# Rescheduling the shared-expert stages (matmul in, tanh, silu, hidden) on PE, ACT and DVE inside the masked-attention phase of layer 1

A Trainium2 kernel in raw Bass, reviewed for correctness before it was run.

## The reference

~~~python
import numpy as np
import jax
import jax.numpy as jnp
def _softmax(x, axis=-1):
    return jax.nn.softmax(x, axis=axis)
def _gelu(x):
    return jax.nn.gelu(x, approximate=True)
def _silu(x):
    return jax.nn.silu(x)
def _sigmoid(x):
    return jax.nn.sigmoid(x)
def _layernorm(x, axis=-1, eps=1e-05):
    m = jnp.mean(x, axis=axis, keepdims=True)
    v = jnp.var(x, axis=axis, keepdims=True)
    return (x - m) / jnp.sqrt(v + eps)
def _scatter_add(tgt, idx, src, axis=0):
    return tgt.at[idx].add(src)
def _segment_sum(src, seg, n):
    return jax.ops.segment_sum(src, seg, n)
kernel_name = 'mk_xattn_ffn_d2_seqx_r8_625b05'
def setup_inputs(seed: int=0):
    np.random.seed(seed)
    _w = jnp.asarray
    def _rec_inputs():
        import jax
        import jax.numpy as jnp
        _rk = jax.random.key(seed)
        x = -0.0003929 + 0.9999 * jax.random.normal(jax.random.fold_in(_rk, 1), (32, 64, 256), jnp.float32)
        _lenS = 64 - jax.random.randint(jax.random.fold_in(_rk, 7), (32,), 0, max(1, 64 // 4) + 1, jnp.int32)
        _lenS2 = 64 - jax.random.randint(jax.random.fold_in(_rk, 8), (32,), 0, max(1, 64 // 4) + 1, jnp.int32)
        _ctx_2048P = jax.random.normal(jax.random.fold_in(_rk, 11), (32, 16, 256), jnp.float32)
        _ctx_2048c = jax.random.dirichlet(jax.random.fold_in(_rk, 511), 0.3 * jnp.ones((16,), jnp.float32), (32, 64))
        _ctx_2048t = jnp.einsum('bsk,bkd->bsd', _ctx_2048c, _ctx_2048P)
        _ctx_2048t = _ctx_2048t * jax.lax.rsqrt(jnp.mean(jnp.square(_ctx_2048t)) + 1e-12) * 0.953939
        ctx_2048 = 2.81802e-05 + 1.00001 * (_ctx_2048t + 0.3 * jax.random.normal(jax.random.fold_in(_rk, 611), (32, 64, 256), jnp.float32))
        _validS = jnp.arange(64)[None, :] < _lenS[:, None]
        _validS2 = jnp.arange(64)[None, :] < _lenS2[:, None]
        _causal = jnp.tril(jnp.ones((64, 64), dtype=bool))
        mask_BxS2_bk0 = jnp.logical_not(jnp.broadcast_to(_validS2[:, :], (32, 64)))
        return (x, ctx_2048, mask_BxS2_bk0)
    x, ctx_2048, mask_BxS2_bk0 = _rec_inputs()
    def _L0_xattn_setup():
        import jax, jax.numpy as jnp
        import numpy as np
        NUM_HEADS = 8
        def _proj(W, x):
            return jnp.einsum('oi,bin->bon', W, x)
        def _split_heads(x, h):
            B, D, N = x.shape
            return x.reshape(B, D, h, N // h).transpose(2, 0, 1, 3)
        def _mha(XQ, XK, XV, Wq, Wk, Wv, Wo):
            B, D, N = XQ.shape
            h = NUM_HEADS
            Nh = N // h
            q = _split_heads(_proj(Wq, XQ), h)
            k = _split_heads(_proj(Wk, XK), h)
            v = _split_heads(_proj(Wv, XV), h)
            scores = jnp.einsum('hbdn,hben->hbde', q, k) / jnp.sqrt(jnp.asarray(Nh, q.dtype))
            p = jax.nn.softmax(scores, axis=-1)
            out = jnp.einsum('hbde,hben->hbdn', p, v)
            attn_heads = out.transpose(1, 2, 0, 3).reshape(B, D, N)
            return _proj(Wo, XQ - attn_heads)
        key = jax.random.key(seed)
        ks = jax.random.split(key, 7)
        B, D, N = (16, 64, 256)
        sc = 1.0 / np.sqrt(D)
        return {'X_Query': jax.random.normal(ks[0], (B, D, N), jnp.float32), 'X_Key': jax.random.normal(ks[1], (B, D, N), jnp.float32), 'X_Value': jax.random.normal(ks[2], (B, D, N), jnp.float32), 'W_q': jax.random.normal(ks[3], (D, D), jnp.float32) * sc, 'W_k': jax.random.normal(ks[4], (D, D), jnp.float32) * sc, 'W_v': jax.random.normal(ks[5], (D, D), jnp.float32) * sc, 'W_o': jax.random.normal(ks[6], (D, D), jnp.float32) * sc}
    _L0_xattn_all = _L0_xattn_setup()
    _L0_xattn_in = {k: v for k, v in _L0_xattn_all.items() if k in ('W_q', 'W_k', 'W_v', 'W_o')}
    del _L0_xattn_all
    def _L0_ffn_setup():
        import jax, jax.numpy as jnp
        import numpy as np
        E, K, D, INTER, SH_INTER = (16, 2, 256, 176, 352)
        ROUTE_SCALE = 1.0
        def _moe_forward(x, gate_w, w1, b1, w2, b2, w3, b3, sw1, sb1, sw2, sb2, sw3, sb3):
            shape = x.shape
            xt = x.reshape(-1, shape[-1])
            T = xt.shape[0]
            probs = jax.nn.softmax((xt @ gate_w.T).astype(jnp.float32), axis=-1)
            topw, topi = jax.lax.top_k(probs, K)
            weights = (topw * ROUTE_SCALE).astype(x.dtype)
            cw = jnp.zeros((T, E), x.dtype).at[jnp.arange(T)[:, None], topi].add(weights)
            def step(acc, p):
                W1, B1, W2, B2, W3, B3, wcol = p
                h = jax.nn.silu(xt @ W1.T + B1) * (xt @ W3.T + B3)
                return (acc + wcol[:, None] * (h @ W2.T + B2), None)
            y, _ = jax.lax.scan(step, jnp.zeros_like(xt), (w1, b1, w2, b2, w3, b3, cw.T))
            z = jax.nn.silu(xt @ sw1.T + sb1) * (xt @ sw3.T + sb3) @ sw2.T + sb2
            return (y + z).reshape(shape)
        key = jax.random.key(seed)
        k = jax.random.split(key, 14)
        s = jnp.float32(0.02)
        return {'x': jax.random.normal(k[0], (2, 64, D), jnp.float32), 'gate_w': jax.random.normal(k[1], (E, D), jnp.float32) * s, 'w1': jax.random.normal(k[2], (E, INTER, D), jnp.float32) * s, 'b1': jax.random.normal(k[3], (E, INTER), jnp.float32) * s, 'w2': jax.random.normal(k[4], (E, D, INTER), jnp.float32) * s, 'b2': jax.random.normal(k[5], (E, D), jnp.float32) * s, 'w3': jax.random.normal(k[6], (E, INTER, D), jnp.float32) * s, 'b3': jax.random.normal(k[7], (E, INTER), jnp.float32) * s, 'sw1': jax.random.normal(k[8], (SH_INTER, D), jnp.float32) * s, 'sb1': jax.random.normal(k[9], (SH_INTER,), jnp.float32) * s, 'sw2': jax.random.normal(k[10], (D, SH_INTER), jnp.float32) * s, 'sb2': jax.random.normal(k[11], (D,), jnp.float32) * s, 'sw3': jax.random.normal(k[12], (SH_INTER, D), jnp.float32) * s, 'sb3': jax.random.normal(k[13], (SH_INTER,), jnp.float32) * s}
    _L0_ffn_all = _L0_ffn_setup()
    _L0_ffn_in = {k: v for k, v in _L0_ffn_all.items() if k in ('gate_w', 'w1', 'b1', 'w2', 'b2', 'w3', 'b3', 'sw1', 'sb1', 'sw2', 'sb2', 'sw3', 'sb3')}
    del _L0_ffn_all
    def _L1_xattn_setup():
        import jax, jax.numpy as jnp
        import numpy as np
        key = jax.random.key(seed)
        k1, k2, k3 = jax.random.split(key, 3)
        B, S, D, M = (8, 256, 256, 128)
        hidden_states = jax.random.normal(k1, (B, S, D), dtype=jnp.float32)
        memory_tokens = jax.random.normal(k2, (B, M, D), dtype=jnp.float32)
        memory_mask = jax.random.randint(k3, (B, M), 0, 2).astype(jnp.bool_)
        return {'hidden_states': hidden_states, 'memory_tokens': memory_tokens, 'memory_mask': memory_mask}
    _L1_xattn_all = _L1_xattn_setup()
    _L1_xattn_in = {k: v for k, v in _L1_xattn_all.items() if k in ()}
    del _L1_xattn_all
    def _L1_ffn_setup():
        import jax, jax.numpy as jnp
        import numpy as np
        HID = 256
        N_EXP = 32
        F_EXP = 96
        TOP_K = 6
        F_SH = 192
        B, S = (1, 128)
        key = jax.random.key(seed)
        ks = jax.random.split(key, 8)
        s = 0.02
        return {'hidden_states': jax.random.normal(ks[0], (B, S, HID), dtype=jnp.float32), 'gate_w': jax.random.normal(ks[1], (HID, N_EXP), dtype=jnp.float32) * s, 'wg': jax.random.normal(ks[2], (N_EXP, HID, F_EXP), dtype=jnp.float32) * s, 'wu': jax.random.normal(ks[3], (N_EXP, HID, F_EXP), dtype=jnp.float32) * s, 'wd': jax.random.normal(ks[4], (N_EXP, F_EXP, HID), dtype=jnp.float32) * s, 'sg': jax.random.normal(ks[5], (HID, F_SH), dtype=jnp.float32) * s, 'su': jax.random.normal(ks[6], (HID, F_SH), dtype=jnp.float32) * s, 'sd': jax.random.normal(ks[7], (F_SH, HID), dtype=jnp.float32) * s}
    _L1_ffn_all = _L1_ffn_setup()
    _L1_ffn_in = {k: v for k, v in _L1_ffn_all.items() if k in ('gate_w', 'wg', 'wu', 'wd', 'sg', 'su', 'sd')}
    del _L1_ffn_all
    return {'x': x, 'ctx_2048': ctx_2048, 'mask_BxS2_bk0': mask_BxS2_bk0, 'L0_xattn_W_q': _L0_xattn_in['W_q'], 'L0_xattn_W_k': _L0_xattn_in['W_k'], 'L0_xattn_W_v': _L0_xattn_in['W_v'], 'L0_xattn_W_o': _L0_xattn_in['W_o'], 'L0_ffn_gate_w': _L0_ffn_in['gate_w'], 'L0_ffn_w1': _L0_ffn_in['w1'], 'L0_ffn_b1': _L0_ffn_in['b1'], 'L0_ffn_w2': _L0_ffn_in['w2'], 'L0_ffn_b2': _L0_ffn_in['b2'], 'L0_ffn_w3': _L0_ffn_in['w3'], 'L0_ffn_b3': _L0_ffn_in['b3'], 'L0_ffn_sw1': _L0_ffn_in['sw1'], 'L0_ffn_sb1': _L0_ffn_in['sb1'], 'L0_ffn_sw2': _L0_ffn_in['sw2'], 'L0_ffn_sb2': _L0_ffn_in['sb2'], 'L0_ffn_sw3': _L0_ffn_in['sw3'], 'L0_ffn_sb3': _L0_ffn_in['sb3'], 'L1_ffn_gate_w': _L1_ffn_in['gate_w'], 'L1_ffn_wg': _L1_ffn_in['wg'], 'L1_ffn_wu': _L1_ffn_in['wu'], 'L1_ffn_wd': _L1_ffn_in['wd'], 'L1_ffn_sg': _L1_ffn_in['sg'], 'L1_ffn_su': _L1_ffn_in['su'], 'L1_ffn_sd': _L1_ffn_in['sd']}
def reference(x, ctx_2048, mask_BxS2_bk0, L0_xattn_W_q, L0_xattn_W_k, L0_xattn_W_v, L0_xattn_W_o, L0_ffn_gate_w, L0_ffn_w1, L0_ffn_b1, L0_ffn_w2, L0_ffn_b2, L0_ffn_w3, L0_ffn_b3, L0_ffn_sw1, L0_ffn_sb1, L0_ffn_sw2, L0_ffn_sb2, L0_ffn_sw3, L0_ffn_sb3, L1_ffn_gate_w, L1_ffn_wg, L1_ffn_wu, L1_ffn_wd, L1_ffn_sg, L1_ffn_su, L1_ffn_sd):
    import jax
    import jax.numpy as jnp
    def _L0_xattn_ref(X_Query, X_Key, X_Value, W_q, W_k, W_v, W_o):
        import jax, jax.numpy as jnp
        import numpy as np
        NUM_HEADS = 8
        def _proj(W, x):
            return jnp.einsum('oi,bin->bon', W, x)
        def _split_heads(x, h):
            B, D, N = x.shape
            return x.reshape(B, D, h, N // h).transpose(2, 0, 1, 3)
        def _mha(XQ, XK, XV, Wq, Wk, Wv, Wo):
            B, D, N = XQ.shape
            h = NUM_HEADS
            Nh = N // h
            q = _split_heads(_proj(Wq, XQ), h)
            k = _split_heads(_proj(Wk, XK), h)
            v = _split_heads(_proj(Wv, XV), h)
            scores = jnp.einsum('hbdn,hben->hbde', q, k) / jnp.sqrt(jnp.asarray(Nh, q.dtype))
            p = jax.nn.softmax(scores, axis=-1)
            out = jnp.einsum('hbde,hben->hbdn', p, v)
            attn_heads = out.transpose(1, 2, 0, 3).reshape(B, D, N)
            return _proj(Wo, XQ - attn_heads)
        return _mha(X_Query, X_Key, X_Value, W_q, W_k, W_v, W_o)
    def _L0_ffn_ref(x, gate_w, w1, b1, w2, b2, w3, b3, sw1, sb1, sw2, sb2, sw3, sb3):
        import jax, jax.numpy as jnp
        import numpy as np
        E, K, D, INTER, SH_INTER = (16, 2, 256, 176, 352)
        ROUTE_SCALE = 1.0
        def _moe_forward(x, gate_w, w1, b1, w2, b2, w3, b3, sw1, sb1, sw2, sb2, sw3, sb3):
            shape = x.shape
            xt = x.reshape(-1, shape[-1])
            T = xt.shape[0]
            probs = jax.nn.softmax((xt @ gate_w.T).astype(jnp.float32), axis=-1)
            topw, topi = jax.lax.top_k(probs, K)
            weights = (topw * ROUTE_SCALE).astype(x.dtype)
            cw = jnp.zeros((T, E), x.dtype).at[jnp.arange(T)[:, None], topi].add(weights)
            def step(acc, p):
                W1, B1, W2, B2, W3, B3, wcol = p
                h = jax.nn.silu(xt @ W1.T + B1) * (xt @ W3.T + B3)
                return (acc + wcol[:, None] * (h @ W2.T + B2), None)
            y, _ = jax.lax.scan(step, jnp.zeros_like(xt), (w1, b1, w2, b2, w3, b3, cw.T))
            z = jax.nn.silu(xt @ sw1.T + sb1) * (xt @ sw3.T + sb3) @ sw2.T + sb2
            return (y + z).reshape(shape)
        return _moe_forward(x, gate_w, w1, b1, w2, b2, w3, b3, sw1, sb1, sw2, sb2, sw3, sb3)
    def _L1_xattn_ref(hidden_states, memory_tokens, memory_mask):
        import jax, jax.numpy as jnp
        import numpy as np
        B, S, D = hidden_states.shape
        scale = 1.0 / jnp.sqrt(jnp.asarray(D, hidden_states.dtype))
        scores = jnp.einsum('bsd,bmd->bsm', hidden_states, memory_tokens) * scale
        neg_inf = jnp.asarray(-1e+30, scores.dtype)
        scores = jnp.where(memory_mask[:, None, :], scores, neg_inf)
        attn = jax.nn.softmax(scores, axis=-1)
        readout = jnp.einsum('bsm,bmd->bsd', attn, memory_tokens)
        valid_b = jnp.any(memory_mask, axis=-1)
        out = jnp.where(valid_b[:, None, None], readout, jnp.zeros_like(readout))
        return out
    def _L1_ffn_ref(hidden_states, gate_w, wg, wu, wd, sg, su, sd):
        import jax, jax.numpy as jnp
        import numpy as np
        HID = 256
        N_EXP = 32
        F_EXP = 96
        TOP_K = 6
        F_SH = 192
        B, S = (1, 128)
        orig_shape = hidden_states.shape
        x = hidden_states.reshape(-1, HID)
        scores = jax.nn.sigmoid(x @ gate_w)
        topk_w, topk_i = jax.lax.top_k(scores, TOP_K)
        topk_w = topk_w / (jnp.sum(topk_w, axis=-1, keepdims=True) + 1e-20)
        combine = jnp.sum(jax.nn.one_hot(topk_i, N_EXP, dtype=topk_w.dtype) * topk_w[..., None], axis=1)
        g = jnp.einsum('td,edf->tef', x, wg)
        u = jnp.einsum('td,edf->tef', x, wu)
        act = jax.nn.silu(g) * u
        routed = jnp.einsum('tef,efd,te->td', act, wd, combine)
        routed = routed.reshape(orig_shape)
        shared = jax.nn.silu(hidden_states @ sg) * (hidden_states @ su) @ sd
        return routed + shared
    x = x + _L0_xattn_ref(_layernorm(x, axis=-1), ctx_2048, ctx_2048, L0_xattn_W_q, L0_xattn_W_k, L0_xattn_W_v, L0_xattn_W_o)
    x = x + _L0_ffn_ref(_layernorm(x, axis=-1), L0_ffn_gate_w, L0_ffn_w1, L0_ffn_b1, L0_ffn_w2, L0_ffn_b2, L0_ffn_w3, L0_ffn_b3, L0_ffn_sw1, L0_ffn_sb1, L0_ffn_sw2, L0_ffn_sb2, L0_ffn_sw3, L0_ffn_sb3)
    x = x + _L1_xattn_ref(_layernorm(x, axis=-1), ctx_2048, mask_BxS2_bk0)
    x = x + _L1_ffn_ref(_layernorm(x, axis=-1), L1_ffn_gate_w, L1_ffn_wg, L1_ffn_wu, L1_ffn_wd, L1_ffn_sg, L1_ffn_su, L1_ffn_sd)
    return x
_drawn_inputs = setup_inputs
def setup_inputs(seed=0):
    import zlib
    import numpy as np
    out = dict(_drawn_inputs(seed))
    spreads = {}
    factors = {'L0_ffn_gate_w': 8.0,
     'L0_ffn_w1': 8.0,
     'L0_ffn_b1': 8.0,
     'L0_ffn_w2': 8.0,
     'L0_ffn_b2': 8.0,
     'L0_ffn_w3': 8.0,
     'L0_ffn_b3': 8.0,
     'L0_ffn_sw1': 4.486,
     'L0_ffn_sb1': 8.0,
     'L0_ffn_sw2': 4.414,
     'L0_ffn_sb2': 4.354,
     'L0_ffn_sw3': 4.417,
     'L0_ffn_sb3': 8.0,
     'L1_ffn_gate_w': 8.0,
     'L1_ffn_wg': 8.0,
     'L1_ffn_wu': 8.0,
     'L1_ffn_wd': 8.0,
     'L1_ffn_sg': 6.37,
     'L1_ffn_su': 6.221,
     'L1_ffn_sd': 6.206}
    for name, (base, spread) in spreads.items():
        noise = np.random.default_rng([zlib.crc32(name.encode()), seed]).standard_normal(out[name].shape)
        drawn = base * np.exp(spread * noise) if base else spread * noise
        out[name] = jnp.asarray(drawn.astype(out[name].dtype))
    for name, factor in factors.items():
        out[name] = (out[name] * factor).astype(out[name].dtype)
    return out
~~~

## The kernel before

This version passed the check below.

Parts that the change does not touch are left out, as marked.

~~~python
import concourse.bass as bass
from concourse import mybir
from contextlib import ExitStack
F32 = mybir.dt.float32
BF16 = mybir.dt.bfloat16
U32 = mybir.dt.uint32
I32 = mybir.dt.int32
U8 = mybir.dt.uint8
ALU = mybir.AluOpType
ACT = mybir.ActivationFunctionType
AX_X = mybir.AxisListType.X
P = 128
B, S, D = 32, 64, 256
TOKENS = B * S
NT = TOKENS // P
DC = D // P
HEADS, HD = 8, 32
HC = HEADS // DC
EPS = 1e-5
DEST = D
WEIGHT = D + 1
ROW = D + 2
LIST = TOKENS + P
RING = 8
TAB_PAD = 8
# ... lines 26 to 35 left out
LAYERS = [
# ... lines 37 to 70 left out
class Phase:
    def __init__(self, nc):
        self.nc, self.taken = nc, []
    def take(self, name):
        self.taken.append(self.nc.alloc_semaphore(name))
# ... lines 76 to 80 left out
def program(nc, a, out):
    ctx = ExitStack()
    with ctx:
        def sb(name, shape, dt=F32):
            return ctx.enter_context(nc.sbuf_tensor(name, shape, dt))
        def sem(name):
            return nc.alloc_semaphore(name)
# ... lines 88 to 111 left out
        m.bank = [ctx.enter_context(nc.psum_tensor(f"bank{i}", [P, 512], F32)) for i in range(6)]
        m.pair = ctx.enter_context(nc.psum_tensor("banks6_7", [P, 2, 512], F32))
        m.lists = [nc.dram_tensor(f"lists{l.n}", (l.list_rows, ROW), F32, kind="Internal").ap() for l in LAYERS]
        m.res = [nc.dram_tensor(f"results{l.n}", (l.out_rows, D), F32, kind="Internal").ap() for l in LAYERS]
# ... lines 116 to 121 left out
        with nc.sbuf_tensor("bias_in", [P, 16 * 352], F32) as m.bias_in:
# ... lines 123 to 155 left out
def setup(nc, m, a):
    ctx = ExitStack()
    with ctx:
# ... lines 159 to 163 left out
        it = ctx.enter_context(nc.sbuf_tensor("iota_tmp", [P, 6 * 32 + 1], I32))
# ... lines 165 to 213 left out
Q, H = 0, 1
class Norms:
    def __init__(self, nc, ctx, m, name, h_lag):
        sb = lambda n, shape: ctx.enter_context(nc.sbuf_tensor(f"{name}_{n}", [P, 2] + shape, F32))
# ... lines 218 to 227 left out
    def sides(self, u, j):
        return [side for side in (Q, H) if exists(self.tile(u, j, side)[0], NT)]
# ... lines 230 to 232 left out
def norm_mean(nc, dve, m, n, u, j):
    for side in n.sides(u, j):
        dve.wait_ge(n.s_stats[side], n.tile(u, j, side)[0] + 1)
        hold(dve, m)
        nc.vector.bn_aggr(n.mv[:, j % 2, side, :], n.stats[:, j % 2, side, :]).then_inc(n.s_mv[side], 1)
def norm_var(nc, dve, m, n, u, j):
    for side in n.sides(u, j):
        dve.wait_ge(n.s_mv[side], n.tile(u, j, side)[0] + 1)
    if n.sides(u, j):
        nc.vector.tensor_scalar(n.var[:, j % 2, :], n.mv[:, j % 2, :, 1], EPS, None, ALU.add).then_inc(n.s_var, 1)
def norm_rstd(nc, pool, m, n, u, j):
# ... lines 244 to 246 left out
    for side in n.sides(u, j):
        wait_reuse(pool, n.s_out[side], n.tile(u, j, side)[0], 2)
# ... lines 249 to 255 left out
def norm_apply(nc, act, m, n, u, j, side, x, readers):
    t, b = n.tile(u, j, side)
# ... lines 258 to 265 left out
class Router:
    def __init__(self, nc, ctx, m, l, bank):
        e, k = l.experts, l.top
        name = f"route{l.n}"
        sb = lambda n, shape, dt=F32: ctx.enter_context(nc.sbuf_tensor(f"{name}_{n}", [P, 2] + shape, dt))
# ... lines 271 to 276 left out
        self.cwT = ctx.enter_context(nc.sbuf_tensor(f"{name}_weightsT", [17, 2, P], F32))
# ... lines 278 to 282 left out
        self.cum = ctx.enter_context(nc.sbuf_tensor(f"{name}_chosen_before", [P, e], BF16))
# ... lines 284 to 297 left out
        tb = lambda n, shape, dt=F32: ctx.enter_context(nc.sbuf_tensor(f"{name}_{n}", shape, dt))
# ... lines 299 to 459 left out
TABLE_STEPS = 11
# ... lines 461 to 494 left out
class Shared:
    def __init__(self, nc, ctx, m, l):
# ... lines 497 to 500 left out
        self.act = ctx.enter_context(nc.sbuf_tensor(f"{name}_tanh", [P, 2, self.chunks, P], F32))
        self.hid = ctx.enter_context(nc.sbuf_tensor(f"{name}_hidden", [P, 2, self.chunks, P], F32))
# ... lines 503 to 505 left out
        if l.bias:
            self.biased = ctx.enter_context(nc.sbuf_tensor(f"{name}_gates", [P, 2, self.chunks, P], F32))
    def places(self, bank):
        return bank[0:self.l.shared[0][1], 0:self.chunks * P].rearrange("p (c n) -> p c n", c=self.chunks)
def shared_pe_in(nc, pe, m, s, r, t, b):
    wait_reuse(pe, s.s_hid, t, 1, s.groups)
    wait_reuse(pe, s.s_x, t, 1)
# ... lines 513 to 517 left out
    last.then_inc(s.s_gu, 1)
def shared_act(nc, act, m, s, t, b):
    act.wait_ge(s.s_gu, t + 1)
    wait_reuse(act, s.s_hid, t, 2, s.groups)
# ... lines 522 to 527 left out
    else:
        fs = s.l.shared[0][1]
        nc.scalar.activation(s.act[0:fs, b, :, :], s.places(s.gates), ACT.Tanh, scale=0.5).then_inc(s.s_act, 1)
def shared_dve_silu(nc, dve, m, s, t, b):
    dve.wait_ge(s.s_act, t + 1)
    rows = slice(0, P if s.l.bias else s.l.shared[0][1])
    gates = s.biased[:, b, :, :] if s.l.bias else s.places(s.gates)
    nc.vector.scalar_tensor_tensor(s.act[rows, b, :, :], s.act[rows, b, :, :], 1.0, gates, ALU.add, ALU.mult).then_inc(s.s_silu, 1)
def shared_dve_hidden(nc, dve, m, s, t, b):
    wait_reuse(dve, s.s_z, t, 2)
    dve.wait_ge(s.s_silu, t + 1)
# ... lines 539 to 563 left out
def attend_heads(nc, m, a):
    l = LAYERS[0]
    ctx = ExitStack()
    with ctx:
        def sb(name, shape, dt=F32):
            return ctx.enter_context(nc.sbuf_tensor(name, shape, dt))
# ... lines 570 to 575 left out
        r = Router(nc, ctx, m, l, h_ps)
        sh = Shared(nc, ctx, m, l)
        qT = sb("qT", [P, 2, DC, 2, S])
        kB = sb("kB", [P, 2, DC, 2, HC, S])
# ... lines 580 to 592 left out
        BH = P // HC
        small = small_loads(m, a)
        m.small_count = len(small)
        with nc.Block() as block:
            @block.tensor
            def _(pe):
# ... lines 599 to 642 left out
                def step(u, j):
# ... lines 644 to 660 left out
                    if exists(t4, NT):
                        shared_pe_out(nc, pe, m, sh, r, t4, b4)
                    if exists(t, NT):
                        scores(t, b)
                    if exists(t3, NT):
                        router_pe_rank(nc, pe, m, r, t3, b3)
                        shared_pe_in(nc, pe, m, sh, r, t3, b3)
                    if exists(t3, NT):
                        router_pe_weights(nc, pe, m, r, t3, b3)
# ... lines 670 to 675 left out
            def _(act):
# ... lines 677 to 701 left out
                def apply(u, j, side, readers):
                    if side in n.sides(u, j):
                        norm_apply(nc, act, m, n, u, j, side, token_rows(m, n.tile(u, j, side)[0]), readers)
                def step(u, j):
# ... lines 706 to 709 left out
                    if exists(t4, NT):
                        router_act_weights(nc, act, m, r, sh.s_z, t4, b4)
                        if isinstance(t4, int) and t4 == 0:
                            act.wait_ge(s_halved, 1)
                        shared_act(nc, act, m, sh, t4, b4)
                    if exists(t1, NT):
                        keep_probsT(t1, b1)
                    if exists(t3, NT):
                        first_small(act, m, t3)
                        router_act_hT(nc, act, m, r, sh.s_gu, t3, b3)
                    if exists(t, NT):
                        keep_qk(t, b)
# ... lines 722 to 750 left out
            def _(dve):
# ... lines 752 to 773 left out
                def step(u, j):
# ... lines 775 to 785 left out
                    if exists(t4, NT):
                        shared_dve_silu(nc, dve, m, sh, t4, b4)
                    if exists(t2, NT):
                        dve.wait_ge(s_x1, t2 + 1)
# ... lines 790 to 792 left out
                    if exists(t4, NT):
                        shared_dve_hidden(nc, dve, m, sh, t4, b4)
                    norm_shift(nc, dve, m, n, u, j)
                    if exists(t3, NT):
# ... lines 797 to 813 left out
                    if exists(t4, NT):
                        shared_dve_add(nc, dve, m, sh, t4)
                    if exists(t3, NT):
                        router_dve_weights0(nc, dve, m, r, t3, b3, u3, 1)
# ... lines 818 to 823 left out
                def halve():
# ... lines 825 to 827 left out
                    v.tensor_scalar(m.sw_out[1][:, :, :], m.sw_out[1][:, :, :], 0.5, None, ALU.mult).then_inc(s_halved, 1)
                v.memset(sh.act[:, :, :, :], 0.0)
                v.memset(sh.biased[:, :, :, :], 0.0)
                v.memset(n.mv[:, :, :, :], 1.0)
                for op in (v.memset(kB[:, :, :, :, :, :], 0.0), v.memset(vB[:, :, :, :, :], 0.0)):
# ... lines 833 to 863 left out
def experts(nc, m, l):
    ctx = ExitStack()
    with ctx:
        def sb(name, shape, dt=F32):
            return ctx.enter_context(nc.sbuf_tensor(f"moe{l.n}_{name}", shape, dt))
# ... lines 869 to 874 left out
        xT, hT = sb("rowsT", [P, 2, DC, P]), sb("hiddenT", [fc, 2, kc, P])
        gu, sil, hid = sb("gate_up", [P, 2, 2 * f]), sb("silu", [P, 2, f]), sb("hidden", [P, 2, f])
        s_in, s_out = [sem(f"rows_in{i}") for i in range(RING)], [sem(f"rows_out{i}") for i in range(RING)]
        s_xT_ps, s_xT, s_gu_ps, s_gu = sem("rowsT_ps"), sem("rowsT_sb"), sem("gate_up_ps"), sem("gate_up_sb")
# ... lines 879 to 881 left out
        with nc.Block() as block:
# ... lines 883 to 982 left out
            def _(dve):
                v = nc.vector
                def add_bias(t, k, e):
                    dve.wait_ge(s_gu_ps, t + 1)
                    wait_reuse(dve, s_hid, t, 2)
                    v.tensor_tensor(gu[:, k % 2, :], gu_ps[k % 2][:, 0:2 * f], m.bias_in[:, bass.ds(e * (2 * f), 2 * f)], ALU.add).then_inc(s_gu, 1)
                def hidden(t, k):
                    dve.wait_ge(s_sil, t + 1)
                    wait_reuse(dve, s_hT_ps, t, 2)
                    up = gu[:, k % 2, f:2 * f] if l.bias else gu_ps[k % 2][:, f:2 * f]
                    v.tensor_tensor(hid[:, k % 2, :], up, sil[:, k % 2, :], ALU.mult).then_inc(s_hid, 1)
                def keep_places(t, k, r):
                    dve.wait_ge(s_in[k], (r + 1) * 16)
                    if not isinstance(t, int) or t >= RING:
                        dve.wait_ge(s_out[k], r * 16)
                    v.tensor_copy(dest[:, k, :], rows[:, k, DEST:DEST + 1].bitcast(I32)).then_inc(s_dest, 1)
                def keep_hiddenT(t, k):
                    dve.wait_ge(s_hT_ps, t + 1)
                    wait_reuse(dve, s_y_ps, t, 2)
                    v.tensor_copy(hT[:, k % 2, :, :], hT_ps[k % 2][0:fc, 0:kc * P].rearrange("p (c n) -> p c n", c=kc)).then_inc(s_hT, 1)
                def scale(t, k, r):
                    dve.wait_ge(s_y_ps, t + 1)
                    if not isinstance(t, int) or t >= RING:
                        dve.wait_ge(s_out[k], r * 16)
                    v.tensor_scalar(y[:, k, :], y_ps[k % 2][:, 0:D], rows[:, k, WEIGHT:ROW], None, ALU.mult).then_inc(s_y, 1)
                def step(u, j, e=None):
                    p1, q1, _r = tile_of(u, j, -1, RING)
                    p2, q2, r2 = tile_of(u, j, -2, RING)
                    p3, q3, r3 = tile_of(u, j, -3, RING)
                    if exists(p1, n) and l.bias:
                        add_bias(p1, q1, e[0])
                    if exists(p2, n):
                        keep_hiddenT(p2, q2)
                        keep_places(p2, q2, r2)
                    if exists(p1, n):
                        hidden(p1, q1)
                    if exists(p3, n) and not l.bias:
                        scale(p3, q3, r3)
                if l.bias:
                    dve.wait_ge(m.sem_weights[l.n], weights_count(l))
                    pipeline(dve, step, n, RING, 0, 3,
                             lambda i, count: table_values(nc, m, mybir.EngineType.DVE, 0, i - 1, count, l.experts - 1))
                else:
                    pipeline(dve, step, n, RING, 0, 3)
            @block.gpsimd
            def _(pool):
                def send(u, j):
                    t, k, _r = tile_of(u, j, 0, RING)
                    if not exists(t, n):
                        return
                    pool.wait_ge(s_y, t + 1)
                    pool.wait_ge(s_dest, t + 1)
                    hold(pool, m)
                    pool.indirect_dma_start(m.res[l.n][:, :], bass.IndirectOffsetOnAxis(ap=dest[:, k, :].bitcast(U32), axis=0),
                                            y[:, k, :], None, bounds_check=l.out_rows - 1, oob_is_err=False).then_inc(s_out[k], 16)
                pipeline(pool, send, n, RING, 0, 0)
                for k in range(RING):
                    pool.wait_ge(s_out[k], 16 * (n // RING))
def attend_masked(nc, m, a):
    l0, l = LAYERS
    ctx = ExitStack()
    with ctx:
        def sb(name, shape, dt=F32):
            return ctx.enter_context(nc.sbuf_tensor("masked_" + name, shape, dt))
        def sem(name):
            return m.phase.take("masked_" + name)
        qT_ps, kT_ps, s_ps, pT_ps, o_ps, h_ps = m.bank
        n = Norms(nc, ctx, m, "norm1", 1)
        r = Router(nc, ctx, m, l, h_ps)
        sh = Shared(nc, ctx, m, l)
        res = sb("results", [P, 2, l0.top * D])
        qT, kT, pT = sb("qT", [P, 2, D]), sb("kT", [P, 2, D]), sb("probsT", [P, 2, P])
        sm, pr = sb("scores", [P, 2, S]), sb("probs", [P, 2, P])
        negmax, sums, rec = sb("neg_row_max", [P, 2, 1]), sb("row_sum", [P, 2, 1]), sb("recip", [P, 2, 1])
        keep, fill, valid = sb("keep", [P, NT, S]), sb("fill", [P, NT, S]), sb("valid", [P, NT])
        ctxt, val = sb("context", [P, 2, D]), sb("values", [P, 2, D])
        s_ctx, s_val = [sem("context_even"), sem("context_odd")], [sem("values_even"), sem("values_odd")]
        s_init, s_mask = sem("zeroed"), sem("mask_steps")
        s_res = [sem("results_even"), sem("results_odd")]
        s_add, s_sum = sem("first_added"), sem("all_added")
        s_qT, s_qT_sb, s_kT_sb, s_sc, s_sm, s_filled, s_max, s_exp = (
            sem("qT_ps"), sem("qT_sb"), sem("kT_sb"), sem("scores_ps"), sem("scores_sb"), sem("scores_filled"), sem("row_max"), sem("probs_done"))
        s_rec, s_valid, s_pT, s_pT_sb, s_o, s_x = sem("recip_done"), sem("scale_done"), sem("probsT_ps"), sem("probsT_sb"), sem("out_ps"), sem("x_done")
        with nc.Block() as block:
            @block.sync
            def _(sp):
                def load_results(t, b):
                    wait_reuse(sp, s_sum, t, 2)
                    sp.dma_start(res[:, b, :], m.res[0][bass.ds(t * (P * l0.top), P * l0.top), :].rearrange("(p k) d -> p (k d)", k=l0.top)).then_inc(s_res[b], 16)
                def load_context(t, b):
                    wait_reuse(sp, s_qT, t, 2)
                    sp.dma_start(ctxt[:, b, :], a["ctx"][bass.ds(t * P, P), :]).then_inc(s_ctx[b], 16)
                def load_values(t, b):
                    wait_reuse(sp, s_o, t, 2)
                    sp.dma_start(val[:, b, :], a["ctx"][bass.ds(t * P, P), :]).then_inc(s_val[b], 16)
                def step(u, j):
                    t0, b0, _u = tile_of(u, j, 2)
                    t, b, _u = tile_of(u, j, 1)
                    t1, b1, _u = tile_of(u, j, 0)
                    if exists(t0, NT):
                        load_results(t0, b0)
                    if exists(t, NT):
                        load_context(t, b)
                    if exists(t1, NT):
                        load_values(t1, b1)
                        load_experts(sp, m, a, l, t1)
                pipeline(sp, step, NT, 2, 2, 0)
            @block.tensor
            def _(pe):
                mm = nc.tensor.matmul
                def turn(t, b, u):
                    pe.wait_ge(s_ctx[b], u * 16 + 16)
                    pe.wait_ge(n.s_out[Q], t + 1)
                    wait_reuse(pe, s_qT_sb, t, 1)
                    wait_reuse(pe, s_kT_sb, t, 1)
                    for c in range(DC):
                        nc.tensor.transpose(qT_ps[:, c * P:(c + 1) * P], n.out[Q][:, b, c * P:(c + 1) * P], m.ident[:, :])
                        last = nc.tensor.transpose(kT_ps[:, c * P:(c + 1) * P], ctxt[:, b, c * P:(c + 1) * P], m.ident[:, :])
                    last.then_inc(s_qT, 1)
                def scores(t, b):
                    pe.wait_ge(s_qT_sb, t + 1)
                    pe.wait_ge(s_kT_sb, t + 1)
                    wait_reuse(pe, s_sm, t, 1)
                    for batch in range(2):
                        rows = slice(64 * batch, 64 * batch + 64)
                        for c in range(DC):
                            cols = slice(c * P + 64 * batch, c * P + 64 * batch + 64)
                            last = mm(s_ps[rows, 0:S], qT[:, b, cols], kT[:, b, cols], start=(c == 0), stop=(c == DC - 1))
                    last.then_inc(s_sc, 1)
                def turn_probs(t, b):
                    pe.wait_ge(s_exp, t + 1)
                    wait_reuse(pe, s_pT_sb, t, 1)
                    nc.tensor.transpose(pT_ps[:, 0:P], pr[:, b, :], m.ident[:, :]).then_inc(s_pT, 1)
                def attend(t, b, u):
                    pe.wait_ge(s_val[b], u * 16 + 16)
                    pe.wait_ge(s_pT_sb, t + 1)
                    wait_reuse(pe, s_x, t, 1)
                    mm(o_ps[:, 0:D], pT[:, b, :], val[:, b, :], start=True, stop=True).then_inc(s_o, 1)
                def step(u, j):
                    t, b, u0 = tile_of(u, j, 0)
                    t1, b1, u1 = tile_of(u, j, -1)
                    t2, b2, _u = tile_of(u, j, -2)
                    t3, b3, _u = tile_of(u, j, -3)
                    if exists(t, NT):
                        turn(t, b, u0)
                    if exists(t3, NT):
                        shared_pe_in(nc, pe, m, sh, r, t3, b3)
                    if exists(t, NT):
                        scores(t, b)
                    if exists(t1, NT):
                        turn_probs(t1, b1)
                    if exists(t2, NT):
                        router_pe_transpose(nc, pe, m, r, n.out[H], n.s_out[H], t2, b2)
                    if exists(t1, NT):
                        attend(t1, b1, u1)
                    if exists(t2, NT):
                        router_pe_logits(nc, pe, m, r, t2, b2)
                    if exists(t3, NT):
                        shared_pe_out(nc, pe, m, sh, r, t3, b3)
                    if exists(t2, NT):
                        router_pe_rank(nc, pe, m, r, t2, b2)
                pe.wait_ge(s_init, 1)
                pipeline(pe, step, NT, 2, 0, 3)
                router_pe_tables(nc, pe, m, r)
            @block.scalar
            def _(act):
                copy = lambda o, i: nc.scalar.activation(o, i, ACT.Copy)
                def keep_qT(t, b):
                    act.wait_ge(s_qT, t + 1)
                    wait_reuse(act, s_sc, t, 2)
                    copy(qT[:, b, :], qT_ps[:, 0:D]).then_inc(s_qT_sb, 1)
                def exps(t, b):
                    act.wait_ge(s_max, t + 1)
                    wait_reuse(act, s_pT, t, 2)
                    wait_reuse(act, s_valid, t, 2)
                    for batch in range(2):
                        rows = slice(64 * batch, 64 * batch + 64)
                        last = nc.scalar.activation(pr[rows, b, 64 * batch:64 * batch + 64], sm[rows, b, :], ACT.Exp,
                                                    bias=negmax[rows, b, :], accum_out=sums[rows, b, :])
                    last.then_inc(s_exp, 1)
                def keep_kT(t, b):
                    wait_reuse(act, s_sc, t, 2)
                    copy(kT[:, b, :], kT_ps[:, 0:D]).then_inc(s_kT_sb, 1)
                def keep_pT(t, b):
                    act.wait_ge(s_pT, t + 1)
                    wait_reuse(act, s_o, t, 2)
                    copy(pT[:, b, :], pT_ps[:, 0:P]).then_inc(s_pT_sb, 1)
                def apply(u, j, side, readers):
                    if side in n.sides(u, j):
                        norm_apply(nc, act, m, n, u, j, side, token_rows(m, n.tile(u, j, side)[0]), readers)
                def step(u, j):
                    t, b, _u = tile_of(u, j, 0)
                    t1, b1, _u = tile_of(u, j, -1)
                    t2, b2, u2 = tile_of(u, j, -2)
                    t3, b3, _u = tile_of(u, j, -3)
                    if exists(t, NT):
                        keep_qT(t, b)
                        keep_kT(t, b)
                    if exists(t1, NT):
                        keep_pT(t1, b1)
                    if exists(t2, NT):
                        router_act_hT(nc, act, m, r, sh.s_gu, t2, b2)
                    if exists(t3, NT):
                        shared_act(nc, act, m, sh, t3, b3)
                    if exists(t, NT):
                        exps(t, b)
                    if exists(t2, NT):
                        router_act_rows(nc, act, m, r, n.out[H], t2, b2, u2)
                        router_act_exps(nc, act, m, r, t2, b2)
                    apply(u, j, Q, [s_qT])
                    apply(u, j, H, [r.s_hT_ps, r.s_rows])
                act.wait_ge(s_init, 1)
                pipeline(act, step, NT, 2, 1, 3)
            @block.gpsimd
            def _(pool):
                def step(u, j):
                    t3, b3, _u = tile_of(u, j, -3)
                    half = l.top // 2
                    if exists(t3, NT):
                        router_pool_send(nc, pool, m, r, t3, b3, range(half))
                    norm_rstd(nc, pool, m, n, u, j)
                    if exists(t3, NT):
                        router_pool_send(nc, pool, m, r, t3, b3, range(half, l.top))
                pipeline(pool, step, NT, 2, 1, 3)
                for b in range(2):
                    pool.wait_ge(r.s_sent[b], 16 * l.top * NT // 2)
            @block.vector
            def _(dve):
                v = nc.vector
                def add_first(t, b, u):
                    dve.wait_ge(s_res[b], u * 16 + 16)
                    v.tensor_tensor(token_rows(m, t), token_rows(m, t), res[:, b, 0:D], ALU.add).then_inc(s_add, 1)
                def add_second(t, b):
                    dve.wait_ge(s_add, t + 1)
                    v.tensor_tensor(token_rows(m, t), token_rows(m, t), res[:, b, D:2 * D], ALU.add).then_inc(s_sum, 1)
                def scale_scores(t, b):
                    dve.wait_ge(s_sc, t + 1)
                    wait_reuse(dve, s_exp, t, 2)
                    v.scalar_tensor_tensor(sm[:, b, :], s_ps[:, 0:S], float(D) ** -0.5, keep[:, bass.ds(t, 1), :].rearrange("p o s -> p (o s)"),
                                           ALU.mult, ALU.mult).then_inc(s_sm, 1)
                def fill_scores(t, b):
                    dve.wait_ge(s_sm, t + 1)
                    v.tensor_tensor(sm[:, b, :], sm[:, b, :], fill[:, bass.ds(t, 1), :].rearrange("p o s -> p (o s)"), ALU.add).then_inc(s_filled, 1)
                def max_scores(t, b):
                    dve.wait_ge(s_filled, t + 1)
                    v.tensor_reduce(negmax[:, b, :], sm[:, b, :], AX_X, ALU.max, negate=True).then_inc(s_max, 1)
                def recip_sums(t, b):
                    dve.wait_ge(s_exp, t + 1)
                    v.reciprocal(rec[:, b, :], sums[:, b, :]).then_inc(s_rec, 1)
                def drop_masked(t, b):
                    dve.wait_ge(s_rec, t + 1)
                    v.tensor_tensor(rec[:, b, :], rec[:, b, :], valid[:, bass.ds(t, 1)], ALU.mult).then_inc(s_valid, 1)
                def residual(t, b):
                    dve.wait_ge(s_valid, t + 1)
                    dve.wait_ge(s_o, t + 1)
                    v.scalar_tensor_tensor(token_rows(m, t), o_ps[:, 0:D], rec[:, b, :], token_rows(m, t), ALU.mult, ALU.add).then_inc(s_x, 1)
                def step(u, j):
                    t0, b0, u0 = tile_of(u, j, 1)
                    t, b, _u = tile_of(u, j, 0)
                    t1, b1, _u = tile_of(u, j, -1)
                    t2, b2, u2 = tile_of(u, j, -2)
                    t3, b3, _u = tile_of(u, j, -3)
                    t4, b4, _u = tile_of(u, j, -4)
                    following, now, before, routed, hidden, added = (exists(k, NT) for k in (t0, t, t1, t2, t3, t4))
                    if added:
                        shared_dve_add(nc, dve, m, sh, t4)
                    if following:
                        add_first(t0, b0, u0)
                    if before:
                        recip_sums(t1, b1)
                    if following:
                        add_second(t0, b0)
                    if before:
                        drop_masked(t1, b1)
                    if now:
                        scale_scores(t, b)
                    if following:
                        dve.wait_ge(s_sum, t0 + 1)
                        norm_stats(nc, dve, m, n, u, j, Q, token_rows(m, t0))
                    if now:
                        fill_scores(t, b)
                    if before:
                        residual(t1, b1)
                    if now:
                        max_scores(t, b)
                    if routed:
                        router_dve_logits(nc, dve, m, r, t2, b2)
                    if hidden:
                        shared_dve_silu(nc, dve, m, sh, t3, b3)
                    if before:
                        dve.wait_ge(s_x, t1 + 1)
                        norm_stats(nc, dve, m, n, u, j, H, token_rows(m, t1))
                    if routed:
                        router_dve_top(nc, dve, m, r, t2, b2)
                    if hidden:
                        shared_dve_hidden(nc, dve, m, sh, t3, b3)
                    norm_mean(nc, dve, m, n, u, j)
                    if routed:
                        router_dve_index(nc, dve, m, r, t2, b2)
                    norm_var(nc, dve, m, n, u, j)
                    if routed:
                        router_dve_onehot(nc, dve, m, r, t2, b2)
                        router_dve_dest(nc, dve, m, r, t2, b2, u2)
                        router_dve_chosen(nc, dve, m, r, t2, b2)
                        router_dve_weights1(nc, dve, m, r, t2, b2, u2, 0)
                    norm_shift(nc, dve, m, n, u, j)
                    if routed:
                        router_dve_weights1(nc, dve, m, r, t2, b2, u2, 1)
                        router_dve_place(nc, dve, m, r, t2, b2)
                        router_dve_weights1(nc, dve, m, r, t2, b2, u2, 2)
                        router_dve_place_of_choice(nc, dve, m, r, t2, b2)
                        router_dve_weights1(nc, dve, m, r, t2, b2, u2, 3)
                    if routed:
                        router_dve_weights1(nc, dve, m, r, t2, b2, u2, 4)
                        router_dve_slot(nc, dve, m, r, t2, b2, u2)
                    if routed:
                        router_dve_weights1(nc, dve, m, r, t2, b2, u2, 5)
                v.memset(n.mv[:, :, :, :], 1.0)
                v.memset(pr[:, :, :], 0.0).then_inc(s_init, 1)
                v.tensor_scalar(keep[:, :, :], m.mask8[:, :, :], 1.0, None, ALU.mult).then_inc(s_mask, 1)
                dve.wait_ge(s_mask, 1)
                v.tensor_scalar(fill[:, :, :], keep[:, :, :], -1.0, 1e30, ALU.add, ALU.mult)
                v.tensor_reduce(valid[:, :], keep[:, :, :], AX_X, ALU.max).then_inc(s_mask, 1)
                dve.wait_ge(s_mask, 2)
                v.memset(r.cum[:, :], 0.0).then_inc(r.s_cum, 1)
                pipeline(dve, step, NT, 2, 1, 4)
                router_dve_tables(nc, dve, m, r)
def finish(nc, m, out):
    l = LAYERS[1]
    ctx = ExitStack()
    with ctx:
        def sem(name):
            return m.phase.take("finish_" + name)
        res = ctx.enter_context(nc.sbuf_tensor("finish_results", [P, 2, l.top * D], F32))
        part = ctx.enter_context(nc.sbuf_tensor("finish_sums", [P, 2, 3 * D], F32))
        s_res = [sem("results_even"), sem("results_odd")]
        s_a, s_b, s_c, s_d = sem("six_to_three"), sem("three_to_two"), sem("two_to_one"), sem("summed")
        s_out = sem("stored")
        with nc.Block() as block:
            @block.sync
            def _(sp):
                def load(u, j):
                    t, b, _u = tile_of(u, j, 0)
                    if not exists(t, NT):
                        return
                    wait_reuse(sp, s_a, t, 2)
                    sp.dma_start(res[:, b, :], m.res[1][bass.ds(t * (P * l.top), P * l.top), :].rearrange("(p k) d -> p (k d)", k=l.top)).then_inc(s_res[b], 16)
                pipeline(sp, load, NT, 2, 0, 0)
            @block.vector
            def _(dve):
                v = nc.vector
                def step(u, j):
                    t, b, r = tile_of(u, j, 0)
                    if not exists(t, NT):
                        return
                    xt = m.x[:, bass.ds(t, 1), :].rearrange("p o n -> p (o n)")
                    dve.wait_ge(s_res[b], r * 16 + 16)
                    v.tensor_tensor(part[:, b, :], res[:, b, 0:3 * D], res[:, b, 3 * D:6 * D], ALU.add).then_inc(s_a, 1)
                    dve.wait_ge(s_a, t + 1)
                    v.tensor_tensor(xt, xt, part[:, b, 0:D], ALU.add).then_inc(s_b, 1)
                    v.tensor_tensor(part[:, b, D:2 * D], part[:, b, D:2 * D], part[:, b, 2 * D:3 * D], ALU.add).then_inc(s_c, 1)
                    dve.wait_ge(s_b, t + 1)
                    dve.wait_ge(s_c, t + 1)
                    v.tensor_tensor(xt, xt, part[:, b, D:2 * D], ALU.add).then_inc(s_d, 1)
                pipeline(dve, step, NT, 2, 0, 0)
            @block.scalar
            def _(act):
                with act.Fori(0, NT) as t:
                    act.wait_ge(s_d, t + 1)
                    act.dma_start(out.rearrange("(t p) d -> p t d", p=P)[:, bass.ds(t, 1), :], m.x[:, bass.ds(t, 1), :]).then_inc(s_out, 16)
                act.wait_ge(s_out, 16 * NT)
def kernel(**inputs):
    import numpy as np
    import concourse.bacc as bacc
    from concourse.bass_utils import run_bass_kernel_spmd as run
    i = {k: np.asarray(v) for k, v in inputs.items()}
    lay = np.ascontiguousarray
    arrays = {
        "x": lay(i["x"].reshape(TOKENS, D)),
        "ctx": lay(i["ctx_2048"].reshape(TOKENS, D)),
        "mask": lay(i["mask_BxS2_bk0"]),
        "w_att": lay(np.concatenate([i[f"L0_xattn_W_{w}"].T for w in "qkvo"], 1)),
        "gate0": lay(i["L0_ffn_gate_w"].T),
        "w13": lay(np.concatenate([i["L0_ffn_w1"], i["L0_ffn_w3"]], 1).transpose(2, 0, 1).reshape(D, -1)),
        "b13": lay(np.concatenate([i["L0_ffn_b1"], i["L0_ffn_b3"]], 1).reshape(-1)),
        "w2": lay(i["L0_ffn_w2"].transpose(2, 0, 1).reshape(176, -1)),
        "b2aug": lay(np.concatenate([i["L0_ffn_b2"], i["L0_ffn_sb2"][None]], 0)),
        "sw13": lay(np.concatenate([i["L0_ffn_sw1"], i["L0_ffn_sw3"]], 0).T),
        "sb13": lay(np.stack([i["L0_ffn_sb1"], i["L0_ffn_sb3"]], 1)),
        "sw2": lay(i["L0_ffn_sw2"].T),
        "gate1": lay(i["L1_ffn_gate_w"]),
        "wgu": lay(np.concatenate([i["L1_ffn_wg"], i["L1_ffn_wu"]], 2).transpose(1, 0, 2).reshape(D, -1)),
        "wd": lay(i["L1_ffn_wd"].transpose(1, 0, 2).reshape(96, -1)),
        "sgu": lay(np.concatenate([i["L1_ffn_sg"], i["L1_ffn_su"]], 1)),
        "sd": lay(i["L1_ffn_sd"]),
    }
    nc = bacc.Bacc("TRN2", target_bir_lowering=False, num_devices=1)
    a = {k: nc.dram_tensor(f"in_{k}", v.shape, mybir.dt.from_np(v.dtype), kind="ExternalInput").ap()
         for k, v in arrays.items()}
    out = nc.dram_tensor("out_x", (TOKENS, D), F32, kind="ExternalOutput").ap()
    program(nc, a, out)
    r = run(nc, [{f"in_{k}": v for k, v in arrays.items()}], core_ids=[0])
    return r.results[0]["out_x"].reshape(B, S, D)
~~~

## The change

The masked-attention phase pipelines attention, routing and the shared expert over 16 tiles on in-order engines. The change moves the shared expert of tile t-3 behind the latency-critical work of newer tiles: its input matmuls go after the router logits on PE, and its tanh goes after the softmax exponentials and the row copies on ACT. Its two DVE products go into the gaps between the dependent routing steps. The arithmetic, buffers and semaphores stay the same; only program order within a step changes.

~~~diff
--- before.py
+++ after.py
@@ -1124,10 +1124,8 @@
                     t2, b2, _u = tile_of(u, j, -2)
                     t3, b3, _u = tile_of(u, j, -3)
                     if exists(t, NT):
                         turn(t, b, u0)
-                    if exists(t3, NT):
-                        shared_pe_in(nc, pe, m, sh, r, t3, b3)
                     if exists(t, NT):
                         scores(t, b)
                     if exists(t1, NT):
                         turn_probs(t1, b1)
@@ -1136,8 +1134,10 @@
                     if exists(t1, NT):
                         attend(t1, b1, u1)
                     if exists(t2, NT):
                         router_pe_logits(nc, pe, m, r, t2, b2)
+                    if exists(t3, NT):
+                        shared_pe_in(nc, pe, m, sh, r, t3, b3)
                     if exists(t3, NT):
                         shared_pe_out(nc, pe, m, sh, r, t3, b3)
                     if exists(t2, NT):
                         router_pe_rank(nc, pe, m, r, t2, b2)
@@ -1181,14 +1181,15 @@
                     if exists(t1, NT):
                         keep_pT(t1, b1)
                     if exists(t2, NT):
                         router_act_hT(nc, act, m, r, sh.s_gu, t2, b2)
-                    if exists(t3, NT):
-                        shared_act(nc, act, m, sh, t3, b3)
                     if exists(t, NT):
                         exps(t, b)
                     if exists(t2, NT):
                         router_act_rows(nc, act, m, r, n.out[H], t2, b2, u2)
+                    if exists(t3, NT):
+                        shared_act(nc, act, m, sh, t3, b3)
+                    if exists(t2, NT):
                         router_act_exps(nc, act, m, r, t2, b2)
                     apply(u, j, Q, [s_qT])
                     apply(u, j, H, [r.s_hT_ps, r.s_rows])
                 act.wait_ge(s_init, 1)
@@ -1266,17 +1267,13 @@
                     if now:
                         max_scores(t, b)
                     if routed:
                         router_dve_logits(nc, dve, m, r, t2, b2)
-                    if hidden:
-                        shared_dve_silu(nc, dve, m, sh, t3, b3)
                     if before:
                         dve.wait_ge(s_x, t1 + 1)
                         norm_stats(nc, dve, m, n, u, j, H, token_rows(m, t1))
                     if routed:
                         router_dve_top(nc, dve, m, r, t2, b2)
-                    if hidden:
-                        shared_dve_hidden(nc, dve, m, sh, t3, b3)
                     norm_mean(nc, dve, m, n, u, j)
                     if routed:
                         router_dve_index(nc, dve, m, r, t2, b2)
                     norm_var(nc, dve, m, n, u, j)
@@ -1289,14 +1286,18 @@
                     if routed:
                         router_dve_weights1(nc, dve, m, r, t2, b2, u2, 1)
                         router_dve_place(nc, dve, m, r, t2, b2)
                         router_dve_weights1(nc, dve, m, r, t2, b2, u2, 2)
+                    if hidden:
+                        shared_dve_silu(nc, dve, m, sh, t3, b3)
+                    if routed:
                         router_dve_place_of_choice(nc, dve, m, r, t2, b2)
                         router_dve_weights1(nc, dve, m, r, t2, b2, u2, 3)
+                    if hidden:
+                        shared_dve_hidden(nc, dve, m, sh, t3, b3)
                     if routed:
                         router_dve_weights1(nc, dve, m, r, t2, b2, u2, 4)
                         router_dve_slot(nc, dve, m, r, t2, b2, u2)
-                    if routed:
                         router_dve_weights1(nc, dve, m, r, t2, b2, u2, 5)
                 v.memset(n.mv[:, :, :, :], 1.0)
                 v.memset(pr[:, :, :], 0.0).then_inc(s_init, 1)
                 v.tensor_scalar(keep[:, :, :], m.mask8[:, :, :], 1.0, None, ALU.mult).then_inc(s_mask, 1)
~~~

## The check

The check is the build for the chip, then a run in the instruction-level simulator with its race detector on. The run must end, and the outputs must be finite and agree with the reference within bounds. The ways it can end:

A. it passes
B. a data race: two accesses to the same memory (SBUF, PSUM or DRAM) that nothing orders, a PSUM bank conflict among them
C. a semaphore race: a wait that different increments can meet, or an increment or clear that is not ordered with a wait and can change what the wait sees
D. deadlock or hang: instructions wait on each other for ever, whether the build finds the cycle, the simulator stops, or the run times out
E. NaN or inf turns up in an output or on the way
F. wrong values: finite, but they differ from the reference by more than the check allows
G. a read of memory that was never written or still holds another tile's data, or an access out of bounds
H. the build refuses the kernel: no space, an operand or instruction that the hardware rules do not allow, or a check of the builder such as low-precision accumulation
I. the chip stops the program with an error

## The review, before the run

The change adds no buffer, instruction or increment, so values, shapes and dtypes match the passing version. What changes is program order on three in-order engines. The risk is a wait that now sits ahead of the work it depends on.

**PE order in step T (after)**
- `turn(T)`, `scores(T)`, `turn_probs(T-1)`, `router_pe_transpose(T-2)`, `attend(T-1)`, `router_pe_logits(T-2)`.
- Then `shared_pe_in(T-3)`, `shared_pe_out(T-3)`, `router_pe_rank(T-2)`.

**DVE order in step T (after)**
- The attention work, `router_dve_logits/top/index/onehot/dest/chosen(T-2)`, then `router_dve_place(T-2)`.
- Then `shared_dve_silu(T-3)`, `router_dve_place_of_choice(T-2)`, `router_dve_weights1(..., 3)`, `shared_dve_hidden(T-3)`, and later `router_dve_slot`.

**Least trusted place: `shared_pe_out` and `router_pe_rank` on PE against `router_dve_place` and `shared_dve_hidden` on DVE**
- `shared_pe_out(T-3)` multiplies the hidden tile of T-3, so it must wait for `s_hid` from `shared_dve_hidden(T-3)`.
- `router_pe_rank(T-2)` follows it on PE. It turns the chosen experts from `router_dve_chosen(T-2)` into ranks in PSUM.
- `router_dve_place(T-2)` is the first placement step after `chosen`. Its name and position say it consumes that rank; its body is not shown. If it did not, `router_dve_place_of_choice` would have to, and that also precedes `hidden`.

First trip with both tiles, T=3 (shared tile 0, routed tile 1):
- PE passes `shared_pe_in(0)` and stops in `shared_pe_out(0)`, because no hidden product of tile 0 exists and `s_hid` is still 0.
- DVE passes `router_dve_chosen(1)` and stops in the placement steps, waiting for rank 1.
- Rank 1 is queued behind `shared_pe_out(0)`, and hidden 0 is queued behind placement 1. Neither can move.

The Trainium skill's PSUM page calls VectorE's queue strict FIFO and says matmuls start and complete in program order. No engine can step around its blocked wait.

In the old order both `shared_dve_silu` and `shared_dve_hidden` came before `router_dve_chosen`, so PE could finish `shared_pe_out(T-3)` and reach the rank. Layer 0 likewise runs `shared_dve_hidden(t4)` before its routed tail. The cycle would be avoided only if `rank` moved ahead of `shared_pe_out`, or `hidden` stayed ahead of `place`. The change does neither.

**Checked and found safe**
- ACT: `shared_act(T-3)` waits for `s_gu`, raised by `shared_pe_in(T-3)`. PE reaches that after `router_pe_logits(T-2)`, whose `router_act_hT` is earlier on ACT. No cycle here.
- `exps(T)` waits for `s_max`, which DVE raises before any placement step.
- `hT` reuse: `router_act_hT(T-2)` takes `sh.s_gu`. Its double-buffered slot was last used by tile T-4, whose `shared_pe_in` ran in step T-1. The later read of T-3 uses the other half.
- Shared PSUM reuse: `wait_reuse(pe, s.s_hid, t, 1, s.groups)` and `wait_reuse(pe, s.s_x, t, 1)` are kept. `shared_dve_add(T-4)` opens DVE's step, so the second is met.
- `shared_dve_silu` and `shared_dve_hidden` keep `s_act`, `s_silu` and the two-deep `s_z` wait. Enough independent work stands between them.
- Counts: each stage still runs once per tile under the same `exists` guard, so totals over 16 tiles are unchanged.
- Merging the two `if routed:` blocks around `weights1(..., 5)` has no effect.
- Races: steps 0 to 2 run no shared work and are unchanged. Step 3 stalls before the moved DVE products run, so a race is unlikely to show first.

Chances: A 6, B 3, C 1, D 87, E 0.5, F 1, G 1, H 0.5, I 0.

Forecast: D.

## The result

The version deadlocked.

~~~text
DeadlockException: Deadlock detected!
simulate(): machine quiescent with 33 timeline(s) still parked — deadlock:
  core 0 I-5384: parked on DeviceAcquire { device: Engine { engine: PE, component: WAIT_STAGE }, role: OTHER, parts: DeviceParts { mask: 65535, mode: 0 } }
  core 0 I-5384: parked on SemWait { wait: SyncWait { sync_type: semaphore, id: 148, ant_name: Some("shared1_hidden_done"), wait_mode: sem_ge_imm, wait_value: Some(1), wait_reg: None }, receive_overhead_ns: 29 }
  core 0 I-5385: parked on DeviceAcquire { device: Engine { engine: PE, component: WAIT_STAGE }, role: OTHER, parts: DeviceParts { mask: 65535, mode: 0 } }
  core 0 I-5386: parked on DeviceAcquire { device: Engine { engine: PE, component: WAIT_STAGE }, role: OTHER, parts: DeviceParts { mask: 65535, mode: 0 } }
  core 0 I-5387: parked on DeviceAcquire { device: Engine { engine: PE, component: WAIT_STAGE }, role: OTHER, parts: DeviceParts { mask: 65535, mode: 0 } }
  core 0 I-5389: parked on DeviceAcquire { device: Engine { engine: PE, component: WAIT_STAGE }, role: OTHER, parts: DeviceParts { mask: 65535, mode: 0 } }
  core 0 I-5802: parked on SemWait { wait: SyncWait { sync_type: semaphore, id: 162, ant_name: Some("masked_qT_ps"), wait_mode: sem_ge_imm, wait_value: Some(5), wait_reg: None }, receive_overhead_ns: 4 }
  core 0 I-6073: parked on SemWait { wait: SyncWait { sync_type: semaphore, id: 133, ant_name: Some("route1_weights"), wait_mode: sem_ge_imm, wait_value: Some(2), wait_reg: None }, receive_overhead_ns: 8 }
  core 0 I-6515: parked on SemWait { wait: SyncWait { sync_type: semaphore, id: 124, ant_name: Some("route1_rank"), wait_mode: sem_ge_imm, wait_value: Some(2), wait_reg: None }, receive_overhead_ns: 7 }
  core 0 I-6516: parked on DeviceAcquire { device: Engine { engine: DVE, component: WAIT_STAGE }, role: OTHER, parts: DeviceParts { mask: 65535, mode: 0 } }
  core 0 I-6518: parked on DeviceAcquire { device: Engine { engine: DVE, component: WAIT_STAGE }, role: OTHER, parts: DeviceParts { mask: 65535, mode: 0 } }
  core 0 I-6520: parked on DeviceAcquire { device: Engine { engine: DVE, component: WAIT_STAGE }, role: OTHER, parts: DeviceParts { mask: 65535, mode: 0 } }
  core 0 I-6522: parked on DeviceAcquire { device: Engine { engine: DVE, component: WAIT_STAGE }, role: OTHER, parts: DeviceParts { mask: 65535, mode: 0 } }
  core 0 I-6524: parked on DeviceAcquire { device: Engine { engine: DVE, component: WAIT_STAGE }, role: OTHER, parts: DeviceParts { mask: 65535, mode: 0 } }
[cut]
~~~

## The repair

A later version passed the same check. Against the failing version:

~~~diff
--- before.py
+++ after.py
@@ -1131,22 +1131,22 @@
                         turn_probs(t1, b1)
                     if exists(t2, NT):
                         router_pe_transpose(nc, pe, m, r, n.out[H], n.s_out[H], t2, b2)
                     if exists(t1, NT):
                         attend(t1, b1, u1)
                     if exists(t2, NT):
                         router_pe_logits(nc, pe, m, r, t2, b2)
                     if exists(t3, NT):
                         shared_pe_in(nc, pe, m, sh, r, t3, b3)
-                    if exists(t3, NT):
-                        shared_pe_out(nc, pe, m, sh, r, t3, b3)
                     if exists(t2, NT):
                         router_pe_rank(nc, pe, m, r, t2, b2)
+                    if exists(t3, NT):
+                        shared_pe_out(nc, pe, m, sh, r, t3, b3)
                 pe.wait_ge(s_init, 1)
                 pipeline(pe, step, NT, 2, 0, 3)
                 router_pe_tables(nc, pe, m, r)
             @block.scalar
             def _(act):
                 copy = lambda o, i: nc.scalar.activation(o, i, ACT.Copy)
                 def keep_qT(t, b):
                     act.wait_ge(s_qT, t + 1)
                     wait_reuse(act, s_sc, t, 2)
~~~

## Why

**The fault.** The change puts a cycle into the program order of two in-order queues. Code order within one step of the failing version:

- PE: `router_pe_logits(t2)`, `shared_pe_in(t3)`, `shared_pe_out(t3)`, then `router_pe_rank(t2)`.
- DVE: `router_dve_chosen(t2)`, `router_dve_place(t2)`, `shared_dve_silu(t3)`, `router_dve_place_of_choice(t2)`, then `shared_dve_hidden(t3)`.

On PE, the shared output matmuls stand ahead of the rank. On DVE, the step that needs the rank stands ahead of the product those matmuls need. `shared_pe_out` needs `s_hid` from `shared_dve_hidden`. The DVE placement work needs the rank from `router_pe_rank`.

**The count.** `t2` is step minus 2 and `t3` is step minus 3. Steps 0 to 2 run no shared work; step 2 ranks tile 0 with nothing shared ahead of it on PE. In step 3, `t3` is 0 and `t2` is 1.

- PE stands at I-5384, waiting for `shared1_hidden_done` to reach 1. No hidden product of layer 1 has been made.
- I-6515 waits for `route1_rank` to reach 2. With one increment per tile this is tile 1. I-6516 and its successors queue for DVE's wait stage behind it.
- The hidden product of tile 0 lies behind I-6515 on DVE. The rank of tile 1 lies behind I-5384 on PE.

The PE wait is not the reuse wait in `shared_pe_in` of tile 1. That would lie in step 4, after `turn(4)`. Something is still parked on `masked_qT_ps` reaching 5, so `turn(4)` has not completed. `keep_qT` of tile 4 on ACT would wait for exactly that value. This wait and the one on `route1_weights` reaching 2 follow from the standstill.

**Why the old order worked.** `shared_dve_silu` and `shared_dve_hidden` stood before `router_dve_chosen`. DVE gave PE its hidden product before it asked for the rank. The change moved the hidden product past the rank wait but left `shared_pe_out` ahead of `router_pe_rank`.

**The repair.** It exchanges two guarded calls on PE: `router_pe_rank(nc, pe, m, r, t2, b2)` now precedes `shared_pe_out(nc, pe, m, sh, r, t3, b3)`. By the names, the rank needs the chosen experts, which DVE produces before its placement steps. In step 3 PE therefore runs `shared_pe_in(0)` and the rank of tile 1, DVE gets through placement and makes the hidden product, and PE, which may already be waiting for it in `shared_pe_out(0)`, goes on. No wait is dropped, so the exchange removes the cycle itself. The version passed the whole check.

The rest of the change stays in the repaired version: the later `shared_pe_in`, the later `shared_act`, both moved DVE products and the merged `if routed:` blocks. Restoring `shared_dve_silu` and `shared_dve_hidden` to their old places would also break the cycle (not run).

**Not settled.** The bodies of the router functions and of `shared_pe_out` are left out. Whether the rank wait sits in `router_dve_place` or in a neighbouring placement step is not shown; either way it precedes `shared_dve_hidden`. The tool lines do not name the engines of the waits on `masked_qT_ps` and `route1_weights`.

## On a chip

The chip would hang as well: the two waits can never be met, whatever the timing. This rests on the code, on the two waits in the tool's report and on the Trainium skill's "PSUM — Partial Sum Buffer", which has VectorE's queue strictly first-in-first-out and matmuls starting and completing in program order; it was not run on a chip.

## The review in hindsight

The review was right, and it named both ends of the cycle. The step that decided it was writing out the PE and DVE orders of one step side by side, then taking the first trip with a tile in both stages: "Rank 1 is queued behind `shared_pe_out(0)`, and hidden 0 is queued behind placement 1." The tool shows the same pair: `shared1_hidden_done` waiting for 1 on PE, and `route1_rank` waiting for 2 with DVE's later instructions queued behind it.

With the body of `router_dve_place` left out, the review said so. It argued that `router_dve_place_of_choice` would otherwise have to consume the rank, and that this also precedes the hidden product. That kept the conclusion independent of which of these two unseen bodies holds the rank wait.

It also compared with the old order and with layer 0, and named the exchange that the repair later made: `rank` ahead of `shared_pe_out`. No real flaw shows in the deciding argument.

## What to carry to other kernels

When a stage is moved later on one in-order engine, look at the engine that consumes its result and list what stands behind the consumer there. If anything in that list has to run, directly or through a third engine, before a wait that the moved stage now stands behind can be met, the queues lock. Trace the first trip in which both pipeline stages hold a tile, because the trips before it can run cleanly. Check the producer's and the consumer's orders together: here one exchange on PE was enough to match the new DVE order.
